# A change to a kernel

A Trainium2 kernel in raw Bass. Each change is traced through the code before it is run; then its result is given, and at the end why.

## The inputs

From the reference program:

~~~python
kernel_name = 'mk_hybrid_d1_jaxref_r4_6a0e86'
~~~

The reference program's inputs, by name, type and shape:

~~~text
L0_attn_a_x: float32 [4, 1024, 256]
L0_attn_a_w_qkv: float32 [768, 256]
L0_attn_a_w_gated: float32 [256, 256]
L0_attn_a_w_proj: float32 [256, 256]
L0_attn_a_gn_weight: float32 [256]
L0_attn_a_gn_bias: float32 [256]
L0_attn_b_time_maa_x: float32 [256]
L0_attn_b_time_maa_wkvrg: float32 [5, 256]
L0_attn_b_tm_w1: float32 [256, 160]
L0_attn_b_tm_w2: float32 [5, 32, 256]
L0_attn_b_time_decay: float32 [256]
L0_attn_b_td_w1: float32 [256, 64]
L0_attn_b_td_w2: float32 [64, 256]
L0_attn_b_time_faaaa: float32 [16, 16]
L0_attn_b_Wr: float32 [256, 256]
L0_attn_b_Wk: float32 [256, 256]
L0_attn_b_Wv: float32 [256, 256]
L0_attn_b_Wg: float32 [256, 256]
L0_attn_b_Wo: float32 [256, 256]
L0_attn_b_ln_w: float32 [256]
L0_attn_b_ln_b: float32 [256]
L0_ffn_Wg: float32 [8, 256]
L0_ffn_bg: float32 [8]
L0_ffn_w1: float32 [8, 512, 256]
L0_ffn_w2: float32 [8, 256, 256]
~~~

## The kernel

This version passes the check below. Parts that the changes do not touch are left out, as marked.

~~~python
from contextlib import ExitStack
import concourse.bass as bass
from concourse import mybir
ALU = mybir.AluOpType
ACT = mybir.ActivationFunctionType
F32 = mybir.dt.float32
BF16 = mybir.dt.bfloat16
AX = mybir.AxisListType.X
P = 128
C = 256
KT = C // P
B, T = 4, 1024
TILES = B * T // P
TPB = T // P
# ... lines 15 to 24 left out
EARLY_XT, EARLY_LOGITS, EARLY_ROWS = 6, 4, 3
# ... lines 26 to 28 left out
def early_logits(home):
    at = EARLY_XT * UNROLL * C
    return home[:, at:at + TILES * NE].rearrange("p (i e) -> p i e", e=NE)
# ... lines 32 to 36 left out
def moments(dve, stats, scratch, mean, vare, step, first, n):
# ... lines 38 to 40 left out
    dve.tensor_tensor(apart, even[:, :, 1], odd[:, :, 1], ALU.subtract).then_inc(step, 1)
# ... lines 42 to 59 left out
def retention(nc, held, semaphores, d, x, x_loaded, x_stats, w_split, home, ident, in_room, w1, w1_loaded, rows, xn_rows, xn_stored, weight, router, gate_consts):
    with ExitStack() as ctx:
        PAIR = 2 * HD
        BUFFERS = 3
        def sb(name, shape, dt=F32):
            if name in in_room:
                return in_room[name]
            return ctx.enter_context(nc.sbuf_tensor("ret_" + name, shape, dt))
# ... lines 68 to 213 left out
        PAIRS = TPB // 2
# ... lines 215 to 228 left out
        def pairs_through(step):
            return sum(b * TPB + at <= step for b in range(B - 1) for at in PROJECTED_AT)
        def gn_read_through(step):
            reads = [(b * TPB + TPB + t, b * GN_STEPS + n) for b in range(B - 1) for t, n in ((3, 3), (4, 9))]
            return max([n for at, n in reads if at <= step], default=0)
        def projected_in(step):
            return [(b, pair) for b in range(B - 1) for pair, at in enumerate(PROJECTED_AT) if b * TPB + at == step]
        with nc.Block() as block:
# ... lines 237 to 288 left out
            def _(pool):
# ... lines 290 to 304 left out
                def x_low(i):
                    pool.wait_ge(xnt_high_ready, i + 1)
                    pool.wait_ge(xnt_ready, i + 1)
                    pool.tensor_tensor(one_pass(xnt_low[:, i % 4, :, :]), xnt[:, i % 2, :, :], xnt_high[:, i % 4, :, :],
                                       ALU.subtract).then_inc(xnt_low_ready, 1)
# ... lines 310 to 328 left out
                def gn_factors(b):
# ... lines 330 to 336 left out
                    pool.tensor_tensor(gn_shift[:], gn_b[:], gn_shift[:], ALU.subtract).then_inc(gn_factors_ready, 1)
                def split_low(n):
                    pool.wait_ge(w_high_ready, n + 1)
                    pool.tensor_tensor(one_pass(w_low[:, n % 2, :]), w_raw[:, n % 2, :], w_high[:, n % 2, :],
                                       ALU.subtract).then_inc(w_low_ready, 1)
                def split_weights_low():
                    pool.wait_ge(qkv_high_ready, 3)
                    pool.tensor_tensor(one_pass(gate_low[:]), w_gate[:], gate_high[:], ALU.subtract).then_inc(qkv_low_ready, 1)
                    pool.tensor_tensor(one_pass(qk_low[:]), w_qk[:], qk_high[:], ALU.subtract).then_inc(qkv_low_ready, 1)
                    pool.tensor_tensor(one_pass(v_low[:]), w_v[:], v_high[:], ALU.subtract).then_inc(qkv_low_ready, 1)
# ... lines 347 to 386 left out
            def _(act):
                def split_weights_high():
                    act.wait_ge(first_consts_loaded, 16 * len(first_consts))
                    act.wait_ge(early_consts_loaded, 16 * len(early_consts))
                    act.activation(one_pass(gate_high[:]), w_gate[:], ACT.Copy).then_inc(qkv_high_ready, 1)
                    act.activation(one_pass(qk_high[:]), w_qk[:], ACT.Copy).then_inc(qkv_high_ready, 1)
                    act.activation(one_pass(v_high[:]), w_v[:], ACT.Copy).then_inc(qkv_high_ready, 1)
                def x_transposed(i):
                    act.wait_ge(xt_in_psum, i + 1)
                    act.activation(one_pass(xnt_high[:, i % 4, :, :]), ps_xt.rearrange("p (k t) -> p k t", k=KT), ACT.Copy) \
                        .then_inc(xnt_high_ready, 1)
                    act.activation(xnt[:, i % 2, :, :], ps_xt.rearrange("p (k t) -> p k t", k=KT), ACT.Copy) \
# ... lines 399 to 408 left out
                def spread_q(i):
# ... lines 410 to 412 left out
                    for h in range(2):
                        act.activation(q_par[:, i % 2, :, h, :], qkt[:, i % 2, 0:KT, :], ACT.Copy, scale=par_of[:, h:h + 1]) \
                            .then_inc(q_par_ready, 1)
                def y_out(i):
                    b, t = step_of(i)
                    act.wait_ge(y_in_psum, i + 1)
                    act.activation(yt[:, b % 2, :, t * P:(t + 1) * P], ps_y.rearrange("p (k t) -> p k t", k=KT),
                                   ACT.Copy).then_inc(yt_ready, 1)
                def v_out(i):
                    act.wait_ge(v_in_psum, i + 1)
                    act.activation(v[:, i % BUFFERS, :], ps_v, ACT.Copy).then_inc(v_ready, 1)
                    for k in range(KT):
                        pairs = v_heads[:, i % BUFFERS, k * HPT:(k + 1) * HPT, :]
                        own = bass.AP(pairs.tensor, pairs.offset, [pairs.ap[0], [4 * HD, HPT // 2], [3 * HD, 2], [1, HD]])
                        act.activation(own, ps_v[:, k * P:(k + 1) * P].rearrange("p (n two e) -> p n two e", two=2, e=HD),
                                       ACT.Copy).then_inc(v_ready, 1)
# ... lines 429 to 432 left out
                def qk_out(i):
                    act.wait_ge(qkt_in_psum, i + 1)
                    act.activation(qkt[:, i % 2, :, :], ps_qkt[:].rearrange("p (j t) -> p j t", j=4),
                                   ACT.Copy).then_inc(qkt_ready, 1)
                def split_high(n):
# ... lines 438 to 440 left out
                    act.activation(one_pass(w_high[:, n % 2, :]), w_raw[:, n % 2, :], ACT.Copy).then_inc(w_high_ready, 1)
                def normed(b, n):
                    act.wait_ge(gn_factors_ready, (b + 1) * GN_FACTORS)
                    if b > 0:
                        act.wait_ge(out_in_psum, b * PAIRS)
# ... lines 446 to 477 left out
                def take_xt(n):
                    act.wait_ge(early_xt_in_psum, n + 1)
                    act.activation(early_xt[n], early_bank[n], ACT.Copy).then_inc(early_xt_by_act, 1)
# ... lines 481 to 493 left out
                act.activation(logits_t, ps_qk[:], ACT.Copy).then_inc(early_logits_t_ready, 1)
# ... lines 495 to 497 left out
            def _(pe):
# ... lines 499 to 622 left out
                def projection(b, pair, into):
                    pe.wait_ge(gated_ready, b * 4 + (2 if pair < PAIRS // 2 else 4))
# ... lines 625 to 666 left out
                def early_transposes(n):
                    pe.wait_ge(x_added, (B - 1) * PAIRS)
# ... lines 669 to 699 left out
                for pair in range(PAIRS):
# ... lines 701 to 712 left out
            def _(dve):
# ... lines 714 to 731 left out
                def norm_first():
                    dve.wait_ge(first_rstd, 1)
                    for i in range(FIRST):
                        dve.tensor_scalar(xn[:, i, :], x[:, i, :], mean[:, 0, i:i + 1], rstd[:, 0, i:i + 1],
                                          ALU.subtract, ALU.mult).then_inc(xn_ready, 1)
# ... lines 737 to 748 left out
                def mask(i):
# ... lines 750 to 752 left out
                    dve.tensor_tensor(probs[:].rearrange("p g k h t -> p (g k h) t"),
                                      score[:].rearrange("p g (h t) -> p (g h) t", t=P),
                                      causal[:].unsqueeze(1).to_broadcast([P, NH, P]), ALU.mult).then_inc(probs_ready, 1)
                def add_state(i):
# ... lines 757 to 762 left out
                    dve.tensor_tensor(into[:], ps_state.rearrange("p (k e) -> p k e", k=KT),
                                      same_in_pair[:].unsqueeze(1).to_broadcast([P, KT, PAIR]), ALU.mult) \
# ... lines 765 to 780 left out
                def gn_variance(b):
                    dve.wait_ge(gn_step, b * GN_STEPS + 3)
                    dve.tensor_tensor(gn_dev[:], parts[:, :, :, 1], gn_mean[:].unsqueeze(2).to_broadcast([P, KT, 4]),
                                      ALU.subtract).then_inc(gn_step, 1)
# ... lines 785 to 802 left out
                def add_out(b, pair, source):
                    dve.wait_ge(out_in_psum, b * PAIRS + pair + 1)
                    two = x[:, b * TPB + 2 * pair:b * TPB + 2 * pair + 2, :]
                    dve.tensor_tensor(two, two, source.rearrange("p (n c) -> p n c", n=2), ALU.add).then_inc(x_added, 1)
                def stats_of_out(b, pair):
                    dve.wait_ge(x_added, b * PAIRS + pair + 1)
# ... lines 809 to 851 left out
                def centre_router():
                    dve.wait_ge(router_means_in_psum, 1)
                    dve.tensor_tensor(router[:], router_raw[:, 0:KT * 32].rearrange("p (k c) -> p k c", k=KT),
                                      ps_qk[:, 0:32].unsqueeze(1).to_broadcast([P, KT, 32]), ALU.subtract).then_inc(router_ready, 1)
# ... lines 856 to 874 left out
                for pair in range(PAIRS):
# ... lines 876 to 880 left out
NE = 8
DIGIT = (NE - 1).bit_length()
FF = 256
TOPK = 2
TOKENS = TILES * P
NTILES = TOPK * TILES + NE - 1
PADDED = -(-NTILES // UNROLL) * UNROLL
# ... lines 888 to 895 left out
SPILL = TOPK * TOKENS
Y_ROWS = SPILL + NTILES * P
BEST_STEPS = 5
SECOND_STEPS = 8
def scaled_logits(dve, logits, rstd, bank, h, i):
    return dve.tensor_tensor(logits[:, i:i + UNROLL, :], bank.rearrange("p (j r) -> p j r", j=UNROLL)[:, :, 32 * h:32 * h + NE],
                             rstd[:, i:i + UNROLL].unsqueeze(2).to_broadcast([P, UNROLL, NE]), ALU.mult)
def choose_best(dve, gate_consts, logits, hits, first, top, best, part, logits_ready, ready_before, step, done_before):
    (TOP, EQ, RANK, BEST, _) = range(done_before + 1, done_before + BEST_STEPS + 1)
    n = part.stop - part.start
    ranks = gate_consts[:, NE:2 * NE].unsqueeze(1).to_broadcast([P, n, NE])
    def of_part(ap):
        return ap.unsqueeze(2).to_broadcast([P, n, NE])
    dve.tensor_tensor(logits[:, part, :], logits[:, part, :], gate_consts[:, 0:NE].unsqueeze(1).to_broadcast([P, n, NE]), ALU.add) \
# ... lines 910 to 920 left out
def choose_second(dve, gate_consts, logits, hits, rest, first, second, top, best, gap, chosen, part, step, done_before):
    (REST, TOP, EQ, RANK, BEST, SECOND, _, _) = range(done_before + 1, done_before + SECOND_STEPS + 1)
    n = part.stop - part.start
    ranks = gate_consts[:, NE:2 * NE].unsqueeze(1).to_broadcast([P, n, NE])
    def of_part(ap):
        return ap.unsqueeze(2).to_broadcast([P, n, NE])
# ... lines 927 to 937 left out
    dve.tensor_tensor(gap[:, part], top[:, 1, part], top[:, 0, part], ALU.subtract).then_inc(step, 1)
    dve.wait_ge(step, SECOND)
    dve.tensor_tensor(chosen[:, part, :], first[:, part, :], second[:, part, :], ALU.add).then_inc(step, 1)
ROUTE_TILES = (("logits", TILES * NE), ("first", TILES * NE), ("second", TILES * NE), ("hits", TILES * NE), ("rest", TILES * NE),
               ("chosen", TILES * NE // 2), ("gap", TILES), ("top", TOPK * TILES), ("best", TOPK * TILES), ("mean", TILES), ("vare", TILES),
               ("rstd", TILES), ("scratch", 3 * TILES), ("expo", TILES))
def route_views(home):
    at, views = REC_COLUMNS, {}
    for n, columns in ROUTE_TILES:
        views[n] = home[:, at:at + columns]
        at += columns
# ... lines 949 to 952 left out
    for n in ("top", "best"):
        views[n] = views[n].rearrange("p (s i) -> p s i", s=TOPK)
    for n, at in (("both", TILES * NE), ("spare", 3 * TILES * NE)):
        views[n] = home[:, REC_COLUMNS + at:REC_COLUMNS + at + TOPK * TILES * NE].rearrange("p (s i e) -> p s i e", s=TOPK, e=NE)
    views["scratch"] = views["scratch"].rearrange("p (n i) -> p n i", n=3)
    return views
def experts(nc, held, semaphores, used, d, x, ln_stats, w_split, name, xn_rows, y_rows, xs_loaded, ys_stored, home, weight, rec_loaded, first_rows, ident, w_gate, gate_consts, w1, w2, w1_loaded, rows, xn_stored, out=None):
    with ExitStack() as ctx:
        def sb(n, shape, dt=F32):
            return ctx.enter_context(nc.sbuf_tensor(f"{name}_{n}", shape, dt))
        def ps(n, shape):
            return ctx.enter_context(nc.psum_tensor(f"{name}_{n}", shape, F32))
        def sem(n):
            semaphores.append(held.enter_context(nc.semaphore(f"{name}_{n}")))
            return semaphores[-1]
        CHOICES = TOPK * TILES
        PAIRS_MOST = 9
        E_COLUMNS = 2 * FF
        X_PLACES = 2
        constants = sb("constants", [P, width(F_ROUTE)])
# ... lines 973 to 984 stand in the diff
            mean, vare, rstd, scratch, top, best, gap, chosen = (views[n] for n in ("mean", "vare", "rstd", "scratch", "top", "best", "gap",
                                                                                    "chosen"))
        else:
            scratch = sb("scratch", [P, 3, TILES])
            mean = sb("mean", [P, TILES])
            vare = sb("vare", [P, TILES])
            rstd = weight[:, 0, :]
            top = sb("top", [P, TOPK, TILES])
            best = sb("best", [P, TOPK, TILES])
            gap = sb("gap", [P, TILES])
            chosen = sb("chosen", [P, NE, TILES], BF16)[:].rearrange("p e i -> p i e")
        offset = sb("offset", [P, TILES]) if ROUTED else weight[:, 1, :]
        silu_idle = sb("silu_idle", [P, 1])
        odds = sb("odds", [P, TILES])
        total = sb("total", [P, TILES])
        running = sb("running", [P, NE * TILES], BF16)
        slot = sb("slot", [P, TILES, NE])
        over = sb("over", [P, NE, TILES])
        tiles_of = sb("tiles_of", [P, NE])
# ... lines 1004 to 1013 stand in the diff
        joined = sb("joined", [P, NTILES])
        joined_bits = joined[:].bitcast(mybir.dt.uint32)
        partition_i = sb("partition_i", [P, NTILES], mybir.dt.uint32)
        number_i = sb("number_i", [P, NTILES], mybir.dt.uint32)
        spill_at = sb("spill_at", [P, NTILES])
        y_at = sb("y_at", [P, NTILES])
        second_y_at = sb("second_y_at", [P, NTILES])
        from_row = sb("from_row", [P, NTILES], mybir.dt.uint32)
        to_row = sb("to_row", [P, NTILES], mybir.dt.uint32)
        passed = sb("passed", [P, NTILES, NE])
        expert_f = sb("expert_f", [P, BEHIND + PADDED + 1])
        experts_f = sb("experts_f", [P, PADDED // UNROLL])
        experts_of = sb("experts_of", [P, PADDED // UNROLL], mybir.dt.int32)
        if ROUTED:
            last_rows = sb("last_rows", [P, UNROLL, C])
        with ExitStack() as routing:
            if ROUTED:
                logits, both, spare = (views[n] for n in ("logits", "both", "spare"))
            else:
                logits = early_logits(home)
                both, spare = (routing.enter_context(nc.sbuf_tensor(f"{name}_{n}", [P, TOPK, TILES, NE], F32)) for n in ("both", "spare"))
# ... lines 1035 to 1042 left out
            with ExitStack() as stage:
                at_row = home[:, 0:CHOICES * P // 2].bitcast(BF16).rearrange("p (i t two) -> p i t two", t=P, two=2)
                number = stage_sb("number", [P, 2, CHOICES // 2, NTILES, 2], BF16)
                in_its_tile = number[:, 1]
# ... lines 1047 to 1052 left out
        if out is not None:
            BACK = TOPK * UNROLL * C
            back = [ap.rearrange("p (s u c) -> p s u c", s=TOPK, u=UNROLL)
# ... lines 1056 to 1062 left out
        table_ready = sem("table_ready")
# ... lines 1064 to 1103 left out
        def moves_of(n):
            return slice(0 if 0 <= n + X_AHEAD < NTILES else 1, 2 if 0 <= n - ACT_LAG < NTILES else 1)
        def moved_in_bank(n):
            return ps_t[:, n % 2, :].rearrange("p (m k t) -> p m k t", m=2, k=KT)[:, moves_of(n)]
        def moves_through(n):
            return n + X_AHEAD + 1
        STEPS = TILES // UNROLL
        ROUNDS = STEPS // 4
        TURNS = PADDED // UNROLL
        HERE_FROM = ROUTED or EARLY_XT
        GROUPS = 4
        FOURS = CHOICES // 4
        PAIRS = (4, 12, 12, 4)
        PAIRS_AT = (0, 4, 16, 28, CHOICES // 2)
        HERE = 1 if ROUTED else ROUNDS
# ... lines 1119 to 1128 stand in the diff
                def store_rows(n):
                    sp.wait_ge(xn_ready, n - (ROUTED or EARLY_ROWS) + 1)
                    sp.dma_start(xn_rows.rearrange("(i p) c -> p i c", p=P)[:, n * UNROLL:(n + 1) * UNROLL, :],
                                 xn_of[n]).then_inc(xn_stored, 16)
                sp.dma_start(constants[:], d["f_route"]).then_inc(consts_loaded, 16)
                for tile, array in first_loads[EARLY_PIECES:]:
                    sp.dma_start(tile, array).then_inc(w1_loaded, 16)
                if ROUTED:
                    for tile, array in second_loads[:2]:
                        sp.dma_start(tile, array).then_inc(w2_loaded, 16)
                    store_rows(ROUTED)
                    for tile, array in second_loads[2:]:
                        sp.dma_start(tile, array).then_inc(w2_loaded, 16)
                else:
                    for n in range(EARLY_ROWS, STEPS):
# ... lines 1144 to 1154 left out
                for u in range(SLOTS):
                    sp.wait_ge(ys_stored[u], 16 * len(range(u, NTILES, SLOTS)))
# ... lines 1157 to 1166 left out
                if out is not None:
                    for n in range(STEPS):
                        if n >= BACKS:
                            store_out(n - BACKS)
                        for s in range(TOPK):
# ... lines 1172 to 1177 left out
                    for h in range(BACKS):
                        sp.wait_ge(back_loaded[h], 16 * TOPK * len(range(h, STEPS, BACKS)))
# ... lines 1180 to 1182 left out
            def _(pool):
# ... lines 1184 to 1198 left out
                pool.wait_ge(route_step, FROM_ROW)
                pool.wait_ge(xn_stored, 16 * STEPS if not ROUTED else 16)
                for n in range(NTILES + SCATTER_LAG):
                    if n < NTILES:
# ... lines 1203 to 1213 left out
                                                ys[:, m % SLOTS, :], None).then_inc(ys_stored[m % SLOTS], 16)
            @block.scalar
            def _(act):
                def take_logits(n):
                    columns = slice(0, P if ROUTED else UNROLL * P)
                    act.wait_ge(logits_t_in_psum, n + 1)
                    if n >= 1:
                        act.wait_ge(logits_in_psum, n)
                    act.activation(logits_t[:, columns], ps_l[:, columns], ACT.Copy).then_inc(logits_t_ready, 1)
                def norm(n):
                    for j in range(UNROLL):
                        i = n * UNROLL + j
                        op = act.activation(xn_of[n][:, j, :], x[:, i, :], ACT.Identity, bias=offset[:, i:i + 1], scale=rstd[:, i:i + 1])
                    op.then_inc(xn_ready, 1)
                def casts():
# ... lines 1229 to 1234 stand in the diff
                    act.activation(odds[:], gap[:], ACT.Exp).then_inc(odds_ready, 1)
                    act.wait_ge(odds_ready, 1)
                    act.activation(silu_idle[:], odds[:, 0:1], ACT.Silu)
                if ROUTED:
                    for k in range(KT):
                        act.wait_ge(xt_in_psum, k + 1)
                        act.activation(xt[:, 0, k, :], ps_xt[0][:, k, :], ACT.Copy).then_inc(xt_ready, 1)
                    take_logits(0)
                    act.wait_ge(ln_offset, 2)
                    norm(ROUTED)
                    casts()
                    shares()
                else:
                    for n in range(2):
                        act.wait_ge(xt_in_psum, n + 1)
                        act.activation(xt[:, n, :, :], ps_xt[n], ACT.Copy).then_inc(xt_ready, 1)
# ... lines 1251 to 1257 left out
                for g in range(GROUPS):
                    act.wait_ge(tiles_marked, g + 1)
                    for four in range(PAIRS_AT[g] // 2, PAIRS_AT[g + 1] // 2):
                        two_pairs = slice(2 * four, 2 * four + 2)
                        act.activation(number[:, 0, two_pairs, :, :], in_its_tile[:, two_pairs, :, :], ACT.Copy,
                                       scale=value[:, four:four + 1]).then_inc(choice_numbers, 1)
# ... lines 1264 to 1270 left out
                def move_high(n):
                    act.wait_ge(moved_in_psum, moves_through(n))
                    act.activation(one_pass(moved[:, n % 3, 0, moves_of(n)]), moved_in_bank(n), ACT.Copy).then_inc(moved_high, 1)
                def turn_of_loop(turn):
                    for n in range(turn * UNROLL, min((turn + 1) * UNROLL, NTILES)):
# ... lines 1276 to 1281 left out
                for n in range(NTILES, NTILES + ACT_LAG):
                    move_high(n)
                act.wait_ge(route_step, SHARE2)
                for n in range(STEPS if out is not None else 0):
                    act.wait_ge(back_loaded[n % BACKS], (n // BACKS + 1) * 16 * TOPK)
                    for j in range(UNROLL):
                        returned = back[n % BACKS][:, 1, j, :]
                        act.activation(returned, returned, ACT.Copy,
                                       scale=weight[:, 1, n * UNROLL + j:n * UNROLL + j + 1]).then_inc(weighted, 1)
            @block.tensor
            def _(pe):
# ... lines 1293 to 1337 left out
                pe.wait_ge(route_step, CHOSEN_ALL)
                through = running[:].rearrange("p (e i) -> p e i", e=NE)
                before = ps_a[:, 0:NE * TILES].rearrange("p (e i) -> p e i", e=NE)
                pe.matmul(ps_a[:, 0:NE * TILES], tri[:], chosen.rearrange("p i e -> p (e i)"), start=True, stop=False)
# ... lines 1342 to 1345 left out
                for g in range(GROUPS):
                    pe.wait_ge(rows_marked, g + 1)
                    for pair in range(PAIRS_AT[g], PAIRS_AT[g + 1]):
                        pe.wait_ge(choice_numbers, pair // 2 + 1)
                        for j in range(2):
                            place_of_four = 2 * (pair % 2) + j
                            mm = pe.matmul(ps_o[:, 0, place_of_four * NTILES:(place_of_four + 1) * NTILES],
                                           at_row[:, pair, :, j], number[:, 0, pair, :, j],
                                           start=(pair + j == 0), stop=(pair == CHOICES // 2 - 1 and j == 1))
                mm.then_inc(choices_in_psum, 1)
                def move(n):
# ... lines 1357 to 1363 left out
                    if x_tile < NTILES:
# ... lines 1365 to 1394 left out
                def turn_of_loop(turn):
                    packed = experts_at(turn)
                    for n in range(turn * UNROLL, min((turn + 1) * UNROLL, NTILES)):
# ... lines 1398 to 1402 left out
                        if n + 1 < NTILES:
                            offset[n + 1] = expert(packed, BEHIND + n % UNROLL + 1)
                            hidden(n + 1, offset[n + 1])
                    if turn == TURNS - 1:
                        for n in range(NTILES - LAG, NTILES):
                            if n + LAG < NTILES + ACT_LAG:
                                move(n + LAG)
                            output(n, n % UNROLL, offset[n])
                pe.wait_ge(route_step, FROM_ROW)
# ... lines 1412 to 1423 left out
            def _(dve):
                def done(op):
                    op.then_inc(route_step, 1)
                def after(step):
                    dve.wait_ge(route_step, step)
                def each(ap):
                    return ap.unsqueeze(2).to_broadcast([P, TILES, NE])
# ... lines 1431 to 1446 left out
                def choose(n):
                    half = slice(n * TILES // ROUNDS, (n + 1) * TILES // ROUNDS)
                    best_of(half, n, n * CHOSEN)
                    after(n * CHOSEN + BEST_STEPS)
                    second_of(half, n * CHOSEN + BEST_STEPS)
                def choose_last():
# ... lines 1453 to 1455 left out
                    after(SECOND_STEPS + BEST_STEPS)
# ... lines 1457 to 1464 left out
                    choose(0)
                    scale()
                    dve.wait_ge(logits_scaled, 1)
                    choose(1)
                after(CHOSEN_ALL)
                dve.wait_ge(constants_ready, 6)
                done(dve.tensor_tensor_scan(running[:], goes_on[:], chosen.rearrange("p i e -> p (e i)"), 0.0, ALU.mult, ALU.add))
                dve.wait_ge(counts_in_psum, 1)
                dve.wait_ge(consts_loaded, CONSTS)
                done(dve.tensor_tensor(over[:], ps_l[:, 0:NE].unsqueeze(2).to_broadcast([P, NE, TILES]),
                                       fills[:].unsqueeze(1).to_broadcast([P, NE, TILES]), ALU.is_gt))
                after(OVER)
                done(dve.tensor_reduce(tiles_of[:], over[:], AX, ALU.add))
                after(TILES_OF)
                done(dve.tensor_tensor_scan(tiles_end[:], ones_row[:], tiles_of[:], 0.0, ALU.mult, ALU.add))
# ... lines 1480 to 1486 stand in the diff
                after(PLACED)
                done(dve.tensor_tensor(spare[:], slot[:].unsqueeze(1).to_broadcast([P, TOPK, TILES, NE]), both[:], ALU.mult))
# ... lines 1489 to 1515 stand in the diff
                    if g + 1 < GROUPS:
                        mark_tiles(g + 1)
                    mark_rows(g)
                dve.wait_ge(choices_in_psum, 1)
                sums = ps_o[:, 0, 0:4 * NTILES].rearrange("p (h u t) -> p h u t", h=2, u=2)
                done(dve.tensor_scalar(doubled[:], sums[:, :, 1, :], 2.0, None, ALU.mult))
                after(DOUBLED)
                done(dve.tensor_tensor(halves[:], doubled[:], sums[:, :, 0, :], ALU.add))
                after(HALVES)
                done(dve.scalar_tensor_tensor(joined[:], halves[:, 1, :], 4.0, halves[:, 0, :], ALU.mult, ALU.add))
                after(JOINED)
                done(dve.tensor_scalar(from_row[:], joined_bits, 16, TOKENS - 1, ALU.logical_shift_right, ALU.bitwise_and))
                done(dve.tensor_tensor(passed[:], tiles_end[:].unsqueeze(1).to_broadcast([P, NTILES, NE]),
                                       count_f[:, 0:NTILES].unsqueeze(2).to_broadcast([P, NTILES, NE]), ALU.is_le))
                after(PASSED)
                numbers = expert_f[:, BEHIND:BEHIND + NTILES]
                done(dve.tensor_reduce(numbers, passed[:], AX, ALU.add))
                after(EXPERT)
                done(dve.tensor_scalar(numbers, numbers, float(NE - 1), None, ALU.min))
                after(CLAMP)
                for n, k in enumerate(reversed(range(PACKS))):
# ... lines 1537 to 1539 left out
                    else:
                        dve.wait_ge(packing, n)
                        dve.scalar_tensor_tensor(experts_f[:], experts_f[:], float(NE), digits, ALU.mult, ALU.add) \
                            .then_inc(packing, 1)
                dve.wait_ge(packing, PACKS)
                done(dve.tensor_copy(experts_of[:], experts_f[:]))
                def rows_of_results():
                    done(dve.tensor_scalar(partition_i[:], joined_bits, 16, P - 1, ALU.logical_shift_right, ALU.bitwise_and))
                    done(dve.tensor_scalar(number_i[:], joined_bits, 23, CHOICES - 1, ALU.logical_shift_right, ALU.bitwise_and))
                    done(dve.scalar_tensor_tensor(spill_at[:], joined[:], 0.0, spill[:], ALU.is_equal, ALU.mult))
                    after(NUMBER)
                    done(dve.scalar_tensor_tensor(y_at[:], partition_i[:], float(TILES), number_i[:], ALU.mult, ALU.add))
                    done(dve.tensor_scalar(second_y_at[:], number_i[:], TILES - 0.5, float(TOKENS - TILES), ALU.is_gt, ALU.mult))
                    after(SECOND_Y_AT)
                    done(dve.tensor_tensor(y_at[:], y_at[:], second_y_at[:], ALU.add))
                    after(Y_SUM)
                    done(dve.tensor_tensor(to_row[:], y_at[:], spill_at[:], ALU.add))
                def shares_of_choices():
# ... lines 1558 to 1560 left out
                    done(dve.tensor_scalar(total[:], odds[:], 1.0, None, ALU.add))
                    after(SUM)
                    done(dve.reciprocal(weight[:, 0, :], total[:]))
                    after(SHARE)
                    done(dve.tensor_tensor(weight[:, 1, :], weight[:, 0, :], odds[:], ALU.mult))
# ... lines 1566 to 1569 left out
                def move_low(n):
                    dve.wait_ge(moved_high, moves_through(n))
                    dve.tensor_tensor(one_pass(moved[:, n % 3, 1, moves_of(n)]), moved_in_bank(n), moved[:, n % 3, 0, moves_of(n)],
                                      ALU.subtract).then_inc(moved_ready, 1)
# ... lines 1574 to 1578 left out
                def turn_of_loop(turn):
                    for n in range(turn * UNROLL, min((turn + 1) * UNROLL, NTILES)):
# ... lines 1581 to 1592 left out
                for n in range(NTILES - LAG, NTILES):
                    if n + LAG < NTILES + ACT_LAG:
                        move_low(n + LAG)
                    y_out(n, n % UNROLL)
                for n in range(STEPS if out is not None else 0):
                    dve.wait_ge(back_loaded[n % BACKS], (n // BACKS + 1) * 16 * TOPK)
                    if n == 0:
                        dve.wait_ge(route_step, SHARE)
                    for j in range(UNROLL):
                        i = n * UNROLL + j
                        dve.scalar_tensor_tensor(x[:, i, :], back[n % BACKS][:, 0, j, :], weight[:, 0, i:i + 1], x[:, i, :],
                                                 ALU.mult, ALU.add).then_inc(x_added, 1)
                    four = slice(n * UNROLL, (n + 1) * UNROLL)
                    dve.wait_ge(weighted, (n + 1) * UNROLL)
                    dve.wait_ge(x_added, n * (UNROLL + 1) + UNROLL)
                    dve.tensor_tensor(x[:, four, :], x[:, four, :], back[n % BACKS][:, 1, :, :], ALU.add).then_inc(x_added, 1)
# ... lines 1609 to 1615 stand in the diff
B_SHAPES = (("same_head", P), ("one_of", 4), ("earlier", 64), ("same_in_pair", 2 * HD), ("head_mean", P))
def width(constants):
    return sum(columns for _, columns in constants)
REC_COLUMNS = width(B_WEIGHTS + B_SHAPES)
HOME = REC_COLUMNS + TOPK * 4 * C + 8
def returned_rows(home):
    return [home[:, REC_COLUMNS + s * 4 * C:REC_COLUMNS + (s + 1) * 4 * C].rearrange("p (i c) -> p i c", i=4) for s in range(TOPK)]
def columns_of(constants):
    return {n: slice(width(constants[:i]), width(constants[:i + 1])) for i, (n, _) in enumerate(constants)}
NMIX = 5
LORA = 32
LORA_D = 64
TC = 512
CT = TC // P
CPB = T // TC
# ... lines 1631 to 1638 left out
def recurrence(nc, held, semaphores, used, d, x, x_stats, y_rows, home, weight, rec_loaded, first_rows, ident, xn_rows, w_gate, gate_consts, in_room, w1, w_split, w1_loaded, name="rec"):
    with ExitStack() as ctx:
# ... lines 1641 to 1647 left out
        def sb(n, shape, dt=F32):
            if n in in_room:
                return in_room[n]
            return ctx.enter_context(nc.sbuf_tensor(f"{name}_{n}", shape, dt))
# ... lines 1652 to 1656 left out
        at = columns_of(B_WEIGHTS + B_SHAPES)
        def const(n):
            return home[:, at[n]]
# ... lines 1660 to 1666 left out
        tm_w2_g = home[0:2 * LORA, at["b_tm_w2_g"]]
# ... lines 1668 to 1820 left out
        def of_blocks(ap, n):
            return ap.unsqueeze(2).to_broadcast([P, ap.shape[1], n])
# ... lines 1823 to 1826 left out
        with nc.Block() as block:
# ... lines 1828 to 1941 left out
            def _(act):
# ... lines 1943 to 1950 left out
                def tokens(c):
# ... lines 1952 to 1957 left out
                    act.activation(xnt[:, :, 0:1], last, ACT.Copy).then_inc(first_column, 1)
                    act.wait_ge(first_column, c + 1)
                    act.wait_ge(xt_in_psum, c + 1)
                    act.activation(xnt[:, :, 1:TC + 1].rearrange("p k (i t) -> p i k t", i=2),
                                   even[:].rearrange("p i (k t) -> p i k t", k=KT), ACT.Copy).then_inc(xnt_ready, 1)
# ... lines 1963 to 1980 left out
                def k_out(c):
                    act.wait_ge(k_in_psum, (c + 1) * KT)
                    act.activation(k[:], even[:], ACT.Copy).then_inc(k_ready, 1)
                def r_out(c):
                    act.wait_ge(r_in_psum, (c + 1) * KT)
                    act.activation(r[:], even[:], ACT.Copy).then_inc(r_ready, 1)
                def v_out(c):
                    act.wait_ge(v_in_psum, c + 1)
                    act.activation(v[:].rearrange("p i c -> p (i c)"), odd_columns, ACT.Copy).then_inc(v_ready, 1)
                def v_heads_out(c):
                    act.wait_ge(v_ready, c * 2 + 1)
                    act.activation(own_columns(v_flat, 0, CT * NH),
                                   v[:].rearrange("p i (n two e) -> p (i n) two e", two=2, e=HD), ACT.Copy).then_inc(v_ready, 1)
                def vt_out(c):
                    act.wait_ge(vt_in_psum, c + 1)
                    act.activation(vt[:].rearrange("p k (h t) -> p (k h) t", h=2), core[:, :, 0:Y0], ACT.Copy).then_inc(vt_ready, 1)
# ... lines 1997 to 2014 left out
                def copy(c, into, source):
                    act.activation(into, source, ACT.Copy).then_inc(k_copied, 1)
# ... lines 2017 to 2032 left out
                def parted(into, source):
                    for e in range(HEADS):
                        act.activation(into(e), source, ACT.Copy, scale=one_of[:, e:e + 1]).then_inc(r_parted, 1)
# ... lines 2036 to 2044 left out
                def mult_out(c):
# ... lines 2046 to 2050 left out
                    act.activation(s_mult[:, :, :, 1:SPC + 1], w[64][:].unsqueeze(2).to_broadcast([P, KT, PAIR, SPC]), ACT.Copy) \
                        .then_inc(s_mult_ready, 1)
                def k_rows_out(c):
                    if c >= 1:
                        act.wait_ge(gated, c * KT)
                    for h in range(2):
                        act.wait_ge(k_rows_in_psum, c * 2 + h + 1)
                        act.activation(silu_g[:, h, :], even[:, h, :], ACT.Copy).then_inc(k_rows_ready, 1)
                def y_raw(c, i):
# ... lines 2060 to 2065 left out
                    act.activation(y[:, :, i * P:(i + 1) * P].rearrange("p k (h t) -> p h k t", h=2),
                                   core[:, :, own].rearrange("p (h k) t -> p h k t", k=KT), ACT.Copy).then_inc(y_out, 1)
                def take_xt(c):
# ... lines 2069 to 2072 left out
                    act.activation(early_xt[c], early_bank[c][:], ACT.Copy).then_inc(early_xt_ready, 1)
                def take_logits(n):
# ... lines 2075 to 2079 left out
                    act.activation(hidden_d[rows, :], bank[rows, 0, :], ACT.Copy).then_inc(early_logits_t_ready, 1)
# ... lines 2081 to 2547 left out
            def _(dve):
                def step(op):
                    op.then_inc(chain, 1)
                def after(c, position):
                    dve.wait_ge(chain, c * CHAIN + position)
                def decay_product(c, n):
                    if n == 1:
                        dve.wait_ge(decay_ready, c + 1)
                    else:
                        after(c, {2: W2, 4: W4, 8: W8, 16: W16, 32: W32}[n])
# ... lines 2558 to 2572 left out
                def to_twos(c):
                    after(c, NEAR_1)
# ... lines 2575 to 2579 left out
                    after(c, K2)
                    step(dve.tensor_tensor(pairs[:, :, 0:1], fours(r)[:, :, 2:3], fours(k)[:, :, 0:1], ALU.mult))
                    after(c, R2)
                    step(dve.tensor_tensor(pairs[:, :, 1:3], fours(r)[:, :, 3:4].to_broadcast([P, KT * FOURS, 2]),
# ... lines 2584 to 2589 left out
                def to_fours(c):
                    after(c, NEAR_3)
                    raise_k(c, 2, blocks(k, 2)[:, :, 0, :], blocks(k, 2)[:, :, 0, :])
                    raise_r(c, 2)
                def k_to_eights(c):
                    after(c, K4)
# ... lines 2596 to 2598 left out
                def k_to_twelves(c):
                    after(c, K8)
# ... lines 2601 to 2610 left out
                def r_to_sixteens(c):
                    after(c, R8)
                    raise_r(c, 8)
                k_32_first = k_32[:].rearrange("p k b i -> p (k b) i")
                def k_to_32(c):
                    after(c, W16)
# ... lines 2617 to 2622 left out
                def k_to_64(c):
                    after(c, K32)
# ... lines 2625 to 2629 left out
                def r_to_64(c):
                    after(c, R32)
# ... lines 2632 to 2641 left out
                def times_v_23(c):
# ... lines 2643 to 2645 left out
                    dve.tensor_tensor(near_23[:, :, :, 0:2], sums[:, :, :, 0:2], of_four[:, :, :, 0:1].to_broadcast([P, KT, FOURS, 2]),
# ... lines 2647 to 2649 left out
                def token_shift(c):
# ... lines 2651 to 2653 left out
                    dve.tensor_tensor(sx[:], xnt[:, :, 0:TC], xnt[:, :, 1:TC + 1], ALU.subtract).then_inc(sx_ready, 1)
# ... lines 2655 to 2690 left out
                def mask(c, i):
# ... lines 2692 to 2696 left out
                    dve.tensor_tensor(probs[:, i % 2, :, :, :], core[:, :, 0:Y0].rearrange("p g (h t) -> p g h t", t=SUB),
                                      earlier[:].unsqueeze(1).unsqueeze(1).to_broadcast([P, GROUPS, HEADS, SUB]), ALU.mult) \
                        .then_inc(probs_ready, 1)
                def additions_out(c):
                    dve.wait_ge(u_in_psum, c + 1)
                    dve.wait_ge(carried, c + 1)
                    for h in range(2):
                        dve.tensor_tensor(s_add[:, :, :, 1 + h:SPC + 1:2],
                                          core[:, KT * h:KT * (h + 1), U0:U0 + CT * PAIR].rearrange("p k (i e) -> p k e i", e=PAIR),
                                          same_in_pair[:].unsqueeze(1).unsqueeze(3).to_broadcast([P, KT, PAIR, CT]), ALU.mult) \
# ... lines 2707 to 2750 left out
                def early_norm(c):
# ... lines 2752 to 2755 left out
                    for j in range(CT):
                        i = c * CT + j
                        op = dve.tensor_scalar(early_xn[c][:, j, :], x[:, i, :], r_of["mean"][:, i:i + 1], r_of["rstd"][:, i:i + 1],
                                               ALU.subtract, ALU.mult)
# ... lines 2760 to 2822 left out
                def centre_values():
# ... lines 2824 to 2827 left out
                    dve.scalar_tensor_tensor(heads, w_v_means[:].unsqueeze(2).to_broadcast([P, KT * NH, HD]), -1.0 / HD, heads,
# ... lines 2829 to 2934 left out
def _shape_constants():
    import numpy as np
    f = np.float32
    half = np.arange(0, HD, 2, dtype=f)
    inv_freq = (f(1.0) / f(10000.0) ** (half / f(HD))).astype(f)
    t = np.arange(T, dtype=f)
    freqs = np.repeat((t[:, None] * inv_freq[None, :]).astype(f), 2, axis=1)
    scale_vec = (half + f(0.4 * HD)) / f(1.4 * HD)
    power = (t - T // 2) / f(512.0)
    scale = np.repeat(scale_vec[None, :].astype(np.float64) ** power[:, None], 2, axis=1)
    cos, sin = np.cos(freqs).astype(np.float64), np.sin(freqs).astype(np.float64)
    sin[:, 0::2] *= -1.0
    gamma = (f(1.0) - f(2.0) ** (f(-5.0) - np.arange(NH, dtype=f))).astype(np.float64)
    decay = gamma[None, :, None] ** np.arange(T, dtype=np.float64)[:, None, None]
    both = []
    for wave in (cos, sin):
        q = decay * (wave * scale)[:, None, :] * HD ** -0.5
        k = (wave / scale)[:, None, :] / decay
        table = np.concatenate([q.reshape(T, C), k.reshape(T, C)], axis=1)
        both.append(np.ascontiguousarray(table.reshape(TPB, P, 2 * C).transpose(1, 0, 2)).astype(f))
    i = np.arange(P)
    head = i // HD
    same = (head[:, None] == head[None, :]).astype(f)
    out = {
        "rope_cos": both[0], "rope_sin": both[1], "ident": np.eye(P, dtype=f),
        "causal": (i[None, :] >= i[:, None]).astype(f),
        "par_of": (head[:, None] % 2 == np.arange(2)[None, :]).astype(f),
        "one_of": (head[:, None] % 4 == np.arange(4)[None, :]).astype(f),
        "same_in_pair": (head[:, None] % 2 == np.arange(2 * HD)[None, :] // HD).astype(f),
        "head_mean": (same / f(HD)).astype(f),
        "same_head": same,
        "earlier": (i[:, None] % 64 // 4 < np.arange(64)[None, :] // 4).astype(f),
# ... lines 2967 to 2969 left out
def _packed(constants, arrays):
    import numpy as np
    parts = [np.asarray(arrays[n]).reshape(arrays[n].shape[0], columns) for n, columns in constants]
    return np.concatenate([np.concatenate([a, np.zeros((P - a.shape[0], a.shape[1]), a.dtype)]) for a in parts], axis=1)
def _laid_out(i):
    import numpy as np
    i = {k: np.asarray(v) for k, v in i.items()}
# ... lines 2977 to 2984 left out
    out = {
# ... lines 2986 to 2989 left out
        "f_w_gate": np.tile(rows(i["L0_ffn_Wg"].T), 32 // NE), "f_b_gate": np.broadcast_to(i["L0_ffn_bg"], (P, NE)),
# ... lines 2991 to 2995 left out
        "b_tm_w2": b["tm_w2"][maps[:-1]].reshape(-1, C), "b_tm_w2_g": np.tile(b["tm_w2"][maps[-1]], (2, 1)),
        "b_decay": column(b["time_decay"]), "b_td_w1": np.tile(rows(b["td_w1"]), 2),
        "b_td_w2": np.tile(b["td_w2"], (2, 1)),
        "b_bonus": column(b["time_faaaa"].reshape(-1)),
        "b_w_r": rows(b["Wr"]), "b_w_k": rows(b["Wk"]),
        "b_w_v": rows(b["Wv"]), "b_w_g": rows(b["Wg"]), "b_w_o": rows(b["Wo"]),
        "b_ln_w": column(b["ln_w"]), "b_ln_b": column(b["ln_b"]),
    }
    out["f_gate"] = _packed(F_GATE, out)
    out["b_weights"] = _packed(B_WEIGHTS, out)
    alone = [n for n in out if n not in [c for c, _ in F_GATE + B_WEIGHTS]]
    return {k: np.ascontiguousarray(out[k]) for k in alone}
def _route_constants():
    import numpy as np
    f = np.float32
    i = np.arange(P)
    out = {
        "tri": (i[:, None] < i[None, :]).astype(f),
# ... lines 3014 to 3019 stand in the diff
    return {"f_route": _packed(F_ROUTE, out)}
_NAMES = ["L0_attn_a_x", "L0_attn_a_w_qkv", "L0_attn_a_w_gated", "L0_attn_a_w_proj", "L0_attn_a_gn_weight",
          "L0_attn_a_gn_bias", "L0_attn_b_time_maa_x", "L0_attn_b_time_maa_wkvrg", "L0_attn_b_tm_w1",
          "L0_attn_b_tm_w2", "L0_attn_b_time_decay", "L0_attn_b_td_w1", "L0_attn_b_td_w2", "L0_attn_b_time_faaaa",
          "L0_attn_b_Wr", "L0_attn_b_Wk", "L0_attn_b_Wv", "L0_attn_b_Wg", "L0_attn_b_Wo", "L0_attn_b_ln_w",
          "L0_attn_b_ln_b", "L0_ffn_Wg", "L0_ffn_bg", "L0_ffn_w1", "L0_ffn_w2"]
def program(nc, d, out):
    xn_rows = nc.dram_tensor("xn_rows", (TOKENS, C), F32, kind="Internal").ap()
    y_rows = nc.dram_tensor("y_rows", (Y_ROWS, C), F32, kind="Internal").ap()
    w_split = nc.dram_tensor("w_split", (3 * KT, 2, P, 2 * SPLIT), F32, kind="Internal").ap()
    with ExitStack() as ctx:
        x = ctx.enter_context(nc.sbuf_tensor("x", [P, TILES, C], F32))
        x_loaded = ctx.enter_context(nc.semaphore("x_loaded"))
        moves = {layer: [[ctx.enter_context(nc.semaphore(f"{layer}_{n}{u}")) for u in range(SLOTS)]
                         for n in ("xs_loaded", "ys_stored")] for layer in ("ffn1", "ffn2")}
        x_stats = ctx.enter_context(nc.sbuf_tensor("x_stats", [P, TILES, 6], F32))
        weight = ctx.enter_context(nc.sbuf_tensor("weight", [P, TOPK, TILES], F32))
# ... lines 3037 to 3039 left out
        home = ctx.enter_context(nc.sbuf_tensor("home", [P, HOME], F32))
# ... lines 3041 to 3061 left out
def kernel(**inputs):
    import numpy as np
# ... lines 3064 to 3071 left out
    return np.ascontiguousarray(got.results[0]["out"].transpose(1, 0, 2)).reshape(B, T, C)
~~~

## The check

Each version is built for the chip and then run in the instruction-level simulator with its race detector on. The run must end, and the outputs must be finite and agree with the reference within bounds. A version can fail by a data race, a semaphore race, a deadlock, NaN or inf, wrong values, a read of memory that it has not written, or a refusal by the build. The simulator fills memory that was never written with NaN and refuses most reads of bytes that still belong to an earlier tile.

## Change 1, to the kernel above

~~~diff
--- before.py
+++ after.py
@@ -973,12 +973,14 @@
         at = columns_of(F_ROUTE)
         ROUTED = 0 if out is None else CHUNKS - 1
         tri_f = constants[:, at["tri"]]
+        row_f = constants[:, at["row"]]
         fills, count_f, value, spill = (constants[:, at[n]] for n in ("fills", "count", "value", "spill"))
         tri = sb("tri", [P, P], BF16)
         ones = sb("ones", [P, P], BF16)
         ones_row = sb("ones_row", [P, NE])
         goes_on = sb("goes_on", [P, NE * TILES])
         number_table = sb("number_table", [P, P, 2], BF16)
+        row_table = sb("row_table", [P, P, 2], BF16)
         expo = sb("expo", [P, TILES])
         if ROUTED:
             views = route_views(home)
@@ -1004,10 +1006,8 @@
         tiles_end = sb("tiles_end", [P, NE])
         row_of = sb("row_of", [P, NE])
         place = sb("place", [P, CHOICES])
-        place_i = sb("place_i", [P, CHOICES], mybir.dt.int32)
-        in_tile_i = sb("in_tile_i", [P, CHOICES], mybir.dt.int32)
+        rounded = sb("rounded", [P, CHOICES])
         in_tile = sb("in_tile", [P, CHOICES], BF16)
-        tile_row = sb("tile_row", [P, CHOICES])
         tile_of = sb("tile_of", [P, CHOICES], BF16)
         doubled = sb("doubled", [P, 2, NTILES])
         halves = sb("halves", [P, 2, NTILES])
@@ -1119,10 +1119,11 @@
         CHOSEN = BEST_STEPS + SECOND_STEPS
         CHOSEN_ALL = HERE * CHOSEN + (SECOND_STEPS if ROUTED else 0)
         CONSTS = 16
+        ROUNDS_TO_ONE = 1.5 * 2 ** 23
         (RUN, OVER, TILES_OF, TILES_END, ROW, SHIFT, PLACED, HITS, POSITIONS,
-         INTEGER, MASKED, IN_TILE, TILE_ROW, TILE_OF, DOUBLED, HALVES, JOINED, FROM_ROW,
+         ROUNDED, TILE_OF, IN_TILE, DOUBLED, HALVES, JOINED, FROM_ROW,
          PASSED, EXPERT, CLAMP, EXPERTS_OF, PARTITION, NUMBER, SPILL_AT, Y_AT, SECOND_Y_AT, Y_SUM, TO_ROW, SUM, SHARE,
-         SHARE2) = range(CHOSEN_ALL + 1, CHOSEN_ALL + 33)
+         SHARE2) = range(CHOSEN_ALL + 1, CHOSEN_ALL + 31)
         with nc.Block() as block:
             @block.sync
             def _(sp):
@@ -1229,6 +1230,8 @@
                     act.wait_ge(consts_loaded, CONSTS)
                     act.activation(tri[:], tri_f[:], ACT.Copy).then_inc(casts_ready, 1)
                     act.activation(number_table[:], count_f[:].unsqueeze(2).to_broadcast([P, P, 2]), ACT.Copy) \
+                        .then_inc(table_ready, 1)
+                    act.activation(row_table[:], row_f[:].unsqueeze(2).to_broadcast([P, P, 2]), ACT.Copy) \
                         .then_inc(table_ready, 1)
                 def shares():
                     act.wait_ge(route_step, CHOSEN_ALL - 1)
@@ -1480,7 +1483,7 @@
                 after(TILES_END)
                 done(dve.tensor_tensor(row_of[:], tiles_end[:], tiles_of[:], ALU.subtract))
                 after(ROW)
-                done(dve.tensor_scalar(row_of[:], row_of[:], float(P), None, ALU.mult))
+                done(dve.tensor_scalar(row_of[:], row_of[:], float(P), -(P - 1) / 2, ALU.mult, ALU.add))
                 after(SHIFT)
                 done(dve.tensor_tensor(slot[:], ps_a[:, 0:NE * TILES].rearrange("p (e i) -> p i e", e=NE),
                                        row_of[:].unsqueeze(1).to_broadcast([P, TILES, NE]), ALU.add))
@@ -1489,27 +1492,23 @@
                 after(HITS)
                 done(dve.tensor_reduce(place[:].rearrange("p (s i) -> p s i", s=TOPK), spare[:], AX, ALU.add))
                 after(POSITIONS)
-                done(dve.tensor_copy(place_i[:], place[:]))
-                after(INTEGER)
-                done(dve.tensor_scalar(in_tile_i[:], place_i[:], P - 1, None, ALU.bitwise_and))
-                after(MASKED)
-                done(dve.tensor_copy(in_tile[:], in_tile_i[:]))
+                done(dve.tensor_scalar(rounded[:], place[:], 1.0 / P, ROUNDS_TO_ONE, ALU.mult, ALU.add))
+                after(ROUNDED)
+                done(dve.tensor_scalar(tile_of[:], rounded[:], ROUNDS_TO_ONE, None, ALU.subtract))
+                after(TILE_OF)
+                done(dve.scalar_tensor_tensor(in_tile[:], tile_of[:], -float(P), place[:], ALU.mult, ALU.add))
                 after(IN_TILE)
-                done(dve.tensor_tensor(tile_row[:], place[:], in_tile[:], ALU.subtract))
-                after(TILE_ROW)
-                done(dve.tensor_scalar(tile_of[:], tile_row[:], 1.0 / P, None, ALU.mult))
-                after(TILE_OF)
-                dve.wait_ge(table_ready, 1)
+                dve.wait_ge(table_ready, 2)
                 def for_each(ap, g, n):
                     return ap.rearrange("p (i two) -> p i two", two=2)[:, PAIRS_AT[g]:PAIRS_AT[g + 1], :].unsqueeze(2) \
                         .to_broadcast([P, PAIRS[g], n, 2])
-                def table(g, n):
-                    return number_table[:, 0:n, :].unsqueeze(1).to_broadcast([P, PAIRS[g], n, 2])
+                def table(g, n, of):
+                    return of[:, 0:n, :].unsqueeze(1).to_broadcast([P, PAIRS[g], n, 2])
                 def mark_tiles(g):
-                    dve.tensor_tensor(in_its_tile[:, PAIRS_AT[g]:PAIRS_AT[g + 1], :, :], table(g, NTILES), for_each(tile_of[:], g, NTILES),
+                    dve.tensor_tensor(in_its_tile[:, PAIRS_AT[g]:PAIRS_AT[g + 1], :, :], table(g, NTILES, number_table), for_each(tile_of[:], g, NTILES),
                                       ALU.is_equal).then_inc(tiles_marked, 1)
                 def mark_rows(g):
-                    dve.tensor_tensor(at_row[:, PAIRS_AT[g]:PAIRS_AT[g + 1], :, :], table(g, P), for_each(in_tile[:], g, P),
+                    dve.tensor_tensor(at_row[:, PAIRS_AT[g]:PAIRS_AT[g + 1], :, :], table(g, P, row_table), for_each(in_tile[:], g, P),
                                       ALU.is_equal).then_inc(rows_marked, 1)
                 mark_tiles(0)
                 for g in range(GROUPS):
@@ -1609,7 +1608,7 @@
                 if out is not None:
                     dve.wait_ge(x_added, STEPS * (UNROLL + 1))
 F_GATE = (("f_w_gate", KT * 32), ("f_b_gate", NE))
-F_ROUTE = (("tri", P), ("rank_of", NE), ("fills", TILES), ("count", P), ("value", TOPK * TILES // 4), ("spill", NTILES))
+F_ROUTE = (("tri", P), ("rank_of", NE), ("fills", TILES), ("count", P), ("row", P), ("value", TOPK * TILES // 4), ("spill", NTILES))
 B_WEIGHTS = (("b_maa_x", KT), ("b_tm_w1", KT * 192), ("b_tm_w2", C), ("b_tm_w2_g", C), ("b_maa", 5 * KT), ("b_td_w1", KT * 128),
              ("b_td_w2", C), ("b_decay", KT), ("b_w_k", KT * C), ("b_w_r", KT * C), ("b_bonus", KT), ("b_w_v", KT * C),
              ("b_w_g", KT * C), ("b_ln_w", KT), ("b_ln_b", KT), ("b_w_o", KT * C))
@@ -3014,6 +3013,7 @@
         "rank_of": np.broadcast_to(NE - np.arange(NE, dtype=f), (P, NE)).copy(),
         "fills": np.broadcast_to(P * np.arange(TILES, dtype=f), (P, TILES)).copy(),
         "count": np.broadcast_to(np.arange(P, dtype=f), (P, P)).copy(),
+        "row": np.broadcast_to(np.arange(P, dtype=f) - (P - 1) / 2, (P, P)).astype(f),
         "value": np.ldexp(1 + np.arange(P)[:, None] / P, 4 * np.arange(TOPK * TILES // 4)[None, :] - 63).astype(f),
         "spill": (SPILL + np.arange(NTILES, dtype=f)[None, :] * P + np.arange(P, dtype=f)[:, None]).copy(),
     }
~~~

### Trace

1. The diff, hunk by hunk.
 - Setup: view `row_f` into `constants`, and new SBUF tile `row_table` [128,128,2] BF16.
 - Tiles: `place_i`, `in_tile_i` and `tile_row` go, and `rounded` [128,64] F32 comes.
 - Step names: `ROUNDS_TO_ONE` is added, and the enumeration on `route_step` is renamed and shortened to `range(CHOSEN_ALL + 1, CHOSEN_ALL + 31)`.
 - `casts()`: a second activation writes `row_table` and increments `table_ready`.
 - `row_of`: one op becomes mult by 128 and add of -63.5.
 - DVE chain: five ops become three, the `table_ready` wait goes from 1 to 2, and `table` takes its source as an argument.
 - `F_ROUTE` and `_route_constants` gain a "row" column block of 128.

2. `row_f` and its bytes. `at = columns_of(F_ROUTE)` gives "row" the columns between "count" and "value". `_packed(F_ROUTE, out)` walks the same tuple, so host and device shift alike. `constants` is `[P, width(F_ROUTE)]`, filled by `sp.dma_start(constants[:], d["f_route"])`. The array is `np.broadcast_to(..., (P, P))`, and `reshape(128, 128)` fits. The array behind `d["f_route"]` comes from `_route_constants`; its declaration as a tensor is in left-out lines. Later blocks "value" and "spill" are reached by name, so their moved columns are followed. No stale offset is printed.

3. Step count. From RUN as 1: OVER 2, TILES_OF 3, TILES_END 4, ROW 5, SHIFT 6, PLACED 7, HITS 8, POSITIONS 9, ROUNDED 10, TILE_OF 11, IN_TILE 12, DOUBLED 13, HALVES 14, JOINED 15, FROM_ROW 16, PASSED 17, EXPERT 18, CLAMP 19, EXPERTS_OF 20, PARTITION 21, NUMBER 22, SPILL_AT 23, Y_AT 24, SECOND_Y_AT 25, Y_SUM 26, TO_ROW 27, SUM 28, SHARE 29, SHARE2 30. That is 30 names, and the range holds 30 numbers. The `done` calls: the scan (1), `over`, `tiles_of`, `tiles_end`, `row_of` subtract, `row_of` scale, `slot`, `spare`, `place` reduce (9), `rounded` (10), `tile_of` (11), `in_tile` (12), `doubled` (13). The old list had 32 and five ops here; two fewer ops, two fewer numbers. The other engines wait by name: Pool and PE `FROM_ROW`, Act `SHARE2`, and `CHOSEN_ALL - 1` lies before the change. No wait is early or unreachable.

4. Does each new DVE op wait for its input? The Trainium skill's VectorE page says the pipeline drain does not make a same-engine read after write safe, so a semaphore is needed. `rounded` reads `place` after `after(POSITIONS)`. `tile_of` reads `rounded` after `after(ROUNDED)`. `in_tile` reads `tile_of` after `after(TILE_OF)`, and `place` is older still. The marks read both after `after(IN_TILE)`, value 12, which exceeds TILE_OF at 11 on a chain where each op waited for the one before. The in-place `row_of` op sits between `after(ROW)` and `after(SHIFT)` as printed. Every edge is held by a wait.

5. Could `wait_ge(table_ready, 2)` be met wrongly or never? Act makes both increments in `casts()`: the first on the `number_table` activation, the second on `row_table`. Value 2 therefore requires both complete. The source `row_f` is under `act.wait_ge(consts_loaded, CONSTS)` with CONSTS 16, one DMA's full increment. `casts()` in the routed branch runs after `norm(ROUTED)` and before `shares()`, and the two activations need nothing from the later DVE steps. In the other branch its call is in left-out lines, but the old wait for 1 already required that call; the added op needs no further semaphore, so no cycle arises. A write to `row_table` occurs once per layer, before its sole reader.

6. Rounding. `TILES` is 32, `NTILES` 71. `slot` is now position + 128·start - 63.5. For a choice in tile k, row r, `place` = 128k + r - 63.5. The one-hot `both` multiplies the other experts to a signed zero, which leaves the sum alone. Exactly one slot is summed, so the shift enters once, not eight times.
 - r=0, k=0: place -63.5, times 1/128 is -0.49609375. Adding 12582912 stays between 2^23 and 2^24, where spacing is 1, and gives 12582912. Subtracting gives 0.
 - r=127, k=0: +0.49609375, again 0.
 - k=35, r=0: 4416.5/128 = 34.504, which rounds to 35.
 - k=70, r=127: 9023.5/128 = 70.496, which rounds to 70.
 No tie is reached, because the largest distance is 63.5/128. The factor 1/128 is exact. The skill gives VectorE as FP32 internal, and the sum is stored to an F32 tile before the subtraction, so the rounding really happens.

7. Is BF16 enough for the new numbers? `tile_of` is at most 70, 7 bits. `in_tile` is r - 63.5, equal to an odd integer of at most 127 over 2, 7 bits, exact in BF16's 8. `row_table` holds the same half-integers, cast by Copy from exact F32. `is_equal` compares -63.5 with -63.5 for r=0, and 63.5 with 63.5 for r=127; exactly one t matches. `number_table` still holds integers 0 to 127, and `mark_tiles` uses its first 71 against `tile_of`. The pairing of tables is right: tiles with `number_table`, rows with `row_table`.

8. Do other readers expect an unshifted `row_of`, `slot` or `place`? The printed readers are `slot`, `spare`, `place` and the new chain. `passed` uses `tiles_end`, computed before the shift, and `experts_f` follows from it. `from_row` and `to_row` come from `joined`, which depends on the marks alone. The removed tiles `place_i`, `in_tile_i` and `tile_row` have no printed reader left.

9. Operand legality. `scalar_tensor_tensor(in_tile[:], tile_of[:], -128.0, place[:], mult, add)` uses the argument order of the `joined` op and reads two SBUF tiles from partition 0, so both start in one quadrant. `slot` keeps its single PSUM input `ps_a`. The two-immediate `tensor_scalar` writes SBUF, as does the broadcast activation. `of[:, 0:n, :]` on a tile [128,128,2] gives shape [128, pairs, n, 2], matching `for_each`.

10. Space per partition: `row_table` 512 B, `constants` 512 B more, `rounded` 256 B, against 3 × 256 B removed: net +512 B. The whole total cannot be formed from the printed lines, and this growth is small. It remains the open margin.

11. Weighing. Steps 3 to 9 found no fault. The riskiest new access is the read of `row_table` in `mark_rows(0)`, closed by `dve.wait_ge(table_ready, 2)`. The riskiest arithmetic, the rounding at tile edges, closes with a distance under one half. The forecast is that the version passes, with the unseen SBUF total as the main residual risk.

Verdict before the run: it passes the check (chance of passing: 90 in 100).

### Result

The version passed the check. It also gave the right result on a Trainium2 chip.

## Why change 1 passed

A near version produced NaN or inf:

~~~text
NonfiniteError: y_rows has 3840 nan elements, 5.859375%
~~~

From that version to this one:

~~~diff
--- before.py
+++ after.py
@@ -1120,5 +1120,5 @@
         CHOSEN_ALL = HERE * CHOSEN + (SECOND_STEPS if ROUTED else 0)
         CONSTS = 16
-        ROUNDS_TO_ONE = float(2 ** 23)
+        ROUNDS_TO_ONE = 1.5 * 2 ** 23
         (RUN, OVER, TILES_OF, TILES_END, ROW, SHIFT, PLACED, HITS, POSITIONS,
          ROUNDED, TILE_OF, IN_TILE, DOUBLED, HALVES, JOINED, FROM_ROW,
~~~

The place most easily broken is the first tile. `row_of` now carries -63.5, so a choice in tile 0, row r has `place` r - 63.5, negative for r up to 63. `rounded` adds `ROUNDS_TO_ONE` to `place` / 128. With `1.5 * 2 ** 23` (12582912) every sum, from -0.49609375 to +70.496 away, stays between 2^23 and 2^24, where fp32 spacing is 1. The subtraction then leaves an integer, and no tie occurs.

The near version used `float(2 ** 23)`. Sums for negative `place` fall below 2^23, where spacing is 0.5. For r = 0 to 31 the quotient is at or below -0.25390625 and rounds to -0.5, so `tile_of` is -0.5. It equals no integer in `number_table`, and `mark_tiles` marks nothing for those 32 choices. Their slots give `joined` 0, so `spill_at` directs their results to spill rows and their own rows of `y_rows` are never written.

The message fits: 3840 NaN elements are 15 rows of 256, out of 65536 elements. That these are 15 of the lost choices within one checked access is likely; the message does not name them. The deciding rule is fp32 spacing: the constants are in the code, and the skill page states FP32 internal for VectorE.

The trace in hindsight. The forecast was right. Step 6 decided it: it put `place` for tile 0, row 0 at -63.5 and noted that the sum "stays between 2^23 and 2^24, where spacing is 1", which is exactly the property the near version loses. Step 7 supplied the other half, exact BF16 values and the right table for each comparison. The recounts hold: 30 names for 30 numbers, 4416.5 / 128 = 34.504, 9023.5 / 128 = 70.496, and net +512 B. Step 5 rested on a left-out line for the `casts()` call in the unrouted branch, and step 10 on an SBUF total that cannot be formed. The pass settles both for the build and simulator. The chip run gave the right result too.

To carry over. When an integer conversion is replaced by adding and subtracting a large fp32 constant, check the smallest and largest operand, negative ones included: every sum must stay in the binade whose spacing is 1, which 2^23 does not ensure below zero and 1.5 * 2^23 does here.
